# A change to a kernel

A Trainium2 kernel in raw Bass. Each change is traced through the code before it is run; then its result is given, and at the end why.

## The inputs

From the reference program:

~~~python
kernel_name = 'mk_xattn_ffn_d1_seqx_r4_265f0b'
~~~

The reference program's inputs, by name, type and shape:

~~~text
x: float32 [8, 112, 512]
ctx_512: float32 [8, 375, 128]
L0_xattn_Wq: float32 [512, 512]
L0_xattn_Wkv_expand: float32 [1024, 128]
L0_xattn_Wout: float32 [512, 512]
L0_ffn_gate_weight: float32 [8, 512]
L0_ffn_gate_up_weights: float32 [8, 704, 512]
L0_ffn_down_weights: float32 [8, 512, 352]
L0_ffn_shared_gate_up: float32 [1408, 512]
L0_ffn_shared_down: float32 [512, 704]
~~~

## The kernel

This version passes the check below. Parts that the changes do not touch are left out, as marked.

~~~python
import numpy as np
import concourse.bass as bass
from concourse import mybir
from concourse.alu_op_type import AluOpType as ALU
ACT = mybir.ActivationFunctionType
F32 = mybir.dt.float32
U32 = mybir.dt.uint32
I32 = mybir.dt.int32
F32R = mybir.dt.float32r
AX = mybir.AxisListType
P = 128
LN_EPS = 1e-5
MASKED = -3.0e38
class SbufMap:
    def __init__(self, nc):
        self.nc = nc
        self.at = -(-nc.sbuf_base // 32) * 32
    def region(self, nbytes):
        start, self.at = self.at, self.at + -(-nbytes // 32) * 32
        assert self.at <= self.nc.sbuf_usable_end, self.at
        return start
    def tensor(self, name, shape, dtype=F32):
        return self.inside([self.region(4 * int(np.prod(shape[1:]))), None], name, shape, dtype)
    def inside(self, cursor, name, shape, dtype=F32):
        nbytes = -(-4 * int(np.prod(shape[1:])) // 32) * 32
        t = self.nc.alloc_sbuf_tensor_at(name, shape, dtype, offset=cursor[0])
        cursor[0] += nbytes
        assert cursor[1] is None or cursor[0] <= cursor[1], name
        return t
def build(nc, x, ctxT, wqT, wkvT, woT, gateT, guT, dnT, sguT, sdnT, out):
    NB, SQ, H = x.shape
    L = ctxT.shape[0]
    C = H // P
    HD = 32
    NH = H // HD
    R = P // HD
    E = guT.shape[0]
    F = dnT.shape[1]
    FS = sdnT.shape[0]
    T = NB * SQ
    TOPK = 2
    NT = (TOPK * T + E * (P - 1)) // P
    BLK = 4
    NBLK = NB // BLK
    W = BLK * SQ
    NX = T // P
    XB = (BLK, NX - BLK)
    X0 = (0, BLK)
    XC = tuple(slice(X0[t] * P, (X0[t] + XB[t]) * P) for t in range(NBLK))
    WX = tuple(n * P for n in XB)
    RING = 2 * P
    assert NX * P == T and NX == 7
    FK = [(k, min(P, F - k)) for k in range(0, F, P)]
    FSK = [(k, min(P, FS - k)) for k in range(0, FS, P)]
    NJ = len(FSK)
    SCALE = float(np.float32(1.0) / np.sqrt(np.float32(HD)))
    assert L == P and NT == 21 and NB == 8 and R == 4
    m = SbufMap(nc)
    GU, DN = C * 2 * F, len(FK) * H
# ... lines 60 to 68 left out
    def loaded_and_split(cursor, name, shape):
        at = cursor[0]
        raw = m.inside(cursor, name, shape)
        lo = nc.alloc_sbuf_tensor_at(name + "_lo", shape, F32R, offset=at)
        return raw, (m.inside(cursor, name + "_hi", shape, F32R), lo)
    w_gate, w_gate2 = loaded_and_split(small, "w_gate", [P, C, E])
# ... lines 75 to 86 left out
    SD_BUF = (0, 1, 2, 0, 2, 1)
# ... lines 88 to 93 left out
    w_o, w_o2 = loaded_and_split(att, "w_o", [P, C, H])
    ctx, ctx2 = loaded_and_split(att, "ctx", [P, NB, SQ])
    mask = m.inside(att, "mask", [SQ, C, SQ])
# ... lines 97 to 100 left out
    qT = m.inside(att, "qT", [P, C, T])
    kT = [m.inside(att, f"kT{i}", [P, C, W]) for i in range(NBLK)]
    v_sb = m.inside(att, "v_sb", [SQ, H])
    score_at = [sg_end, shared_end - 2 * 4 * 2 * H]
    RP = 2
# ... lines 106 to 112 left out
    x2T = (nc.alloc_sbuf_tensor_at("x2T_hi", [P, C, T], F32R, offset=x2T_at),
           nc.alloc_sbuf_tensor_at("x2T_lo", [P, C, T], F32R, offset=wq_at))
    keep = [att[0], wq_at]
    keep_from = keep[0]
    XW = H + 8
# ... lines 118 to 155 left out
    before = sb("before", [P, NX + 1, E])
# ... lines 157 to 171 left out
    bank = [nc.alloc_psum_tensor(f"bank{i}", [P, 512], F32) for i in range(8)]
    S = bank[0:4]
    A, B, CC, D = bank[4:8]
    xs_dram = nc.dram_tensor("xs_dram", [NT * P, XW], F32, kind="Internal")
    def ring_parts(b):
        at = b * SQ % RING
        first = min(SQ, RING - at)
        parts = [(slice(at, at + first), slice(0, first))]
        if first < SQ:
            parts.append((slice(0, SQ - first), slice(first, SQ)))
        return parts
    names = (
        "x0 x0b xrest wq wkv wo wgate ctx0 ctx1 wsg0 wsg1 wsd0 wsd1 wsd2 we we_late "
        "const zt sel zero "
        "ctx_hi ctx_lo wkv_hi wkv_lo wkv_lo2 wq_hi wq_lo wq_lo2 wo_hi wo_lo wg_hi wg_lo wsg_hi wsg_lo wsd_hi wsd_lo "
        "bs1 st1 rs1a rs1b xn T1 xnT_hi xnT_lo Q QT K KT V Vs "
        "pmask S ms mask exp rr prob prob3 PT probT O oT_hi oT_lo "
        "op x1 bs2 st2 rs2a rs2b x2n T2 x2T_hi x2T_lo "
        "lgT lgs lg rt rtc lexp trip rank rk pos scat1 w2 scat2 tok ysum0 dest "
        "sg ssil sact sact_hi sact_lo sdn sres "
        "xin Tx xs_hi xs_lo gu_hi gu_lo dn_hi dn_lo eg esil eact Ta aT_hi aT_lo aT edn_split edn ey yst").split()
    s = {n: nc.alloc_semaphore(f"s_{n}") for n in names}
    with nc.Block() as block:
        @block.sync
        def _(sp):
            tiles_of = lambda dram, n0, n1: dram[n0 * P:n1 * P, :].rearrange("(n p) d -> p n d", p=P)
            x_rows = x.rearrange("b q d -> (b q) d")
            def load_ctx(k):
                at = slice(k * BLK, (k + 1) * BLK)
                sp.dma_start(ctx[:, at, :], ctxT[:, at, 0:SQ]).then_inc(s[f"ctx{k}"], 16)
            load_ctx(0)
            sp.dma_start(xres[:, 0, :], x_rows[0:P, :]).then_inc(s["x0"], 16)
            sp.dma_start(w_kv[:, :], wkvT).then_inc(s["wkv"], 16)
            sp.dma_start(xres[:, 1:BLK, :], tiles_of(x_rows, 1, BLK)).then_inc(s["x0b"], 16)
            sp.dma_start(w_q[:, :, :], wqT.rearrange("(c p) d -> p c d", p=P)).then_inc(s["wq"], 16)
            sp.dma_start(xres[:, BLK:NX, :], tiles_of(x_rows, BLK, NX)).then_inc(s["xrest"], 16)
            load_ctx(1)
            sp.dma_start(w_o[:, :, :], woT.rearrange("(c p) d -> p c d", p=P)).then_inc(s["wo"], 16)
            sp.dma_start(w_gate[:, :, :], gateT).then_inc(s["wgate"], 16)
            def load_sg(j):
                k, w = FSK[j]
                for n in range(2):
                    sp.dma_start(w_sg[j % 2][:, :, n * w:(n + 1) * w], sguT[:, :, n * FS + k:n * FS + k + w])\
                        .then_inc(s[f"wsg{j % 2}"], 16)
            def load_sd(j):
                k, w = FSK[j]
                sp.dma_start(w_sd[SD_BUF[j]][0:w, :], sdnT[k:k + w, :]).then_inc(s[f"wsd{SD_BUF[j]}"], 16)
            for j in range(2):
                load_sg(j)
                load_sd(j)
            sp.wait_ge(s["zt"], 2)
            sp.dma_start(xs_dram[:, :].rearrange("(n p) d -> p n d", p=P),
                         no_row[:, :].unsqueeze(1).to_broadcast([P, NT, XW])).then_inc(s["zero"], 16)
            sp.dma_start(out[T:T + P, :], no_row[:, 0:H]).then_inc(s["ysum0"], 16)
            def load_gu(e, sem):
                sp.dma_start(w_gu[:, e * GU:(e + 1) * GU], guT[e].rearrange("p c f -> p (c f)")).then_inc(sem, 16)
            def load_dn(e, sem):
                k2 = F // P * P
                at = w_dn[:, e * DN:(e + 1) * DN].rearrange("p (k d) -> p k d", d=H)
                sp.dma_start(at[:, 0:k2 // P, :],
                             dnT[e, 0:k2, :].rearrange("(k p) d -> p k d", p=P)).then_inc(sem, 16)
                sp.dma_start(at[0:F - k2, k2 // P, :], dnT[e, k2:F, :]).then_inc(sem, 16)
            sp.wait_ge(s["op"], NX)
            def next_sg(j):
                sp.wait_ge(s["sg"], NBLK * (j - 1))
                load_sg(j)
            def next_sd(j):
                if j >= 3:
                    sp.wait_ge(s["sdn"], NX * (SD_BUF.index(SD_BUF[j]) + 1))
                load_sd(j)
            def load_x(i):
                sp.dma_start(xs_in[:, 0:H], xs_dram[bass.ds(i * P, P), 0:H]).then_inc(s["xin"], 16)
# ... lines 244 to 273 left out
            def start_sum(n0, n1):
                sp.dma_start(tiles_of(out, n0, n1), xres[:, n0:n1, :]).then_inc(s["ysum0"], 16)
# ... lines 276 to 287 left out
        def _(pool):
            cnt = [0]
            def own(ins):
                cnt[0] += 1
                ins.then_inc(s["sel"], 1)
                pool.wait_ge(s["sel"], cnt[0])
# ... lines 294 to 299 left out
            pool.iota(no_row[:, H:H + 1].bitcast(I32), [[0, 1]], base=T, channel_multiplier=1).then_inc(s["zt"], 1)
            own(pool.memset(mask[:, :, :], 0.0))
            pool.affine_select(out=mask[:, :, :], in_=mask[:, :, :], compare_op=ALU.is_ge, fill=MASKED, base=0,
                               pattern=[[0, C], [-1, SQ]], channel_multiplier=1).then_inc(s["const"], 1)
            pool.wait_ge(s["const"], 3)
            def normalised(b, r):
                pool.wait_ge(s["rr"], R * b + r + 1)
                pool.tensor_tensor(prob[r][:, :, :], prob[r][:, :, :],
                                   rrow[:, r, :].unsqueeze(2).to_broadcast([SQ, C, SQ]), ALU.mult)\
                    .then_inc(s["prob3"], 1)
            def rstd(n, stats, var, rs, mv, own_sem, done):
                pool.wait_ge(s[stats], n + 1)
                pool.tensor_scalar(var[:, n, :], mv[:, n, 1:2], LN_EPS, 1.0, ALU.add, ALU.mult).then_inc(s[own_sem], 1)
                pool.wait_ge(s[own_sem], n + 1)
                pool.tensor_tensor(rs[:, n, :], var[:, n, :], minus_half[:, :], ALU.pow).then_inc(s[done], 1)
# ... lines 315 to 324 left out
            for n in range(BLK, NX):
                rstd(n, "st1", var1, rstd1, mv1, "rs1a", "rs1b")
            pool.wait_ge(s["wo"], 16)
            pool.tensor_copy(w_o2[0][:, :, :], w_o[:, :, :]).then_inc(s["wo_hi"], 1)
            pool.wait_ge(s["wo_hi"], 1)
            pool.tensor_tensor(w_o2[1][:, :, :], w_o[:, :, :], w_o2[0][:, :, :].bitcast(F32), ALU.subtract)\
# ... lines 331 to 358 left out
            def scatter(k, sem):
                for n in range(NX):
                    pool.indirect_dma_start(
                        out=xs_dram[:, :], out_offset=bass.IndirectOffsetOnAxis(ap=slot_i[:, k, n:n + 1], axis=0),
                        in_=x2n[:, n, :], in_offset=None).then_inc(s[sem], 16)
            scatter(0, "scat1")
            pool.wait_ge(s["scat1"], 16 * NX)
# ... lines 366 to 370 left out
            for i in range(NT):
# ... lines 372 to 374 left out
                pool.indirect_dma_start(
                    out=out[:, :], out_offset=bass.IndirectOffsetOnAxis(ap=dest[:, i, 0:1], axis=0),
                    in_=y_sb[i % 2][:, :], in_offset=None, compute_op=ALU.add).then_inc(s["yst"], 16)
        @block.tensor
        def _(pe):
            def transposes(dst, src):
                for c in range(C):
                    ins = pe.transpose(dst[:, c * P:(c + 1) * P], src[:, c * P:(c + 1) * P], ident[:, :])
                return ins
            def product(dst, terms, start=True, stop=True, first=0, last=None):
                passes = [(a[i], b[j]) for a, b in terms for i, j in ((1, 0), (0, 1), (0, 0))]
                for n, (a, b) in list(enumerate(passes))[first:last]:
                    ins = pe.matmul(dst, a, b, start=start and n == 0, stop=stop and n == len(passes) - 1)
                return ins
            def both(pair, *at):
                return tuple(t[at] for t in pair)
            every = slice(None)
            def t1(n, bank_):
                pe.wait_ge(s["xn"], n + 1)
                transposes(bank_, xn[n % 2]).then_inc(s["T1"], 1)
            def q_proj(k, j, bank_):
                product(bank_[:, 0:WX[k]], [(both(w_q2, every, c, slice(j * P, (j + 1) * P)), both(xnT[k], every, c, every))
                                        for c in range(C)]).then_inc(s["Q"], 1)
            def k_proj(k, j, bank_):
                product(bank_[:, 0:W], [(both(w_kv2, every, slice(j * P, (j + 1) * P)),
                                         both(ctx2, every, slice(k * BLK, (k + 1) * BLK), every))]).then_inc(s["K"], 1)
            def v_proj(n):
                product(A[0:SQ, :], [(both(ctx2, every, n, every), both(w_kv2, every, slice(H, 2 * H)))])\
                    .then_inc(s["V"], 1)
            def out_proj(n, first, last):
                pe.wait_ge(s["oT_hi"], n + 2)
                pe.wait_ge(s["oT_lo"], n + 2)
                at = n * P % RING
                ins = product(D[:, :], [(both(oT, every, c, slice(at, at + P)), both(w_o2, every, c, every))
                                        for c in range(C)], first=first, last=last)
                if last == 3 * C:
                    ins.then_inc(s["op"], 1)
            def t2(n):
                pe.wait_ge(s["x2n"], n + 1)
                transposes(B, x2n[:, n, :]).then_inc(s["T2"], 1)
            def scores(b):
                k, cols, q_cols = b // BLK, slice(b % BLK * SQ, (b % BLK + 1) * SQ), slice(b * SQ, (b + 1) * SQ)
                pe.wait_ge(s["QT"], C * (k + 1))
                pe.wait_ge(s["KT"], C * (k + 1))
                if b == 0:
                    pe.wait_ge(s["pmask"], 2)
                else:
                    pe.wait_ge(s["exp"], R * (b - 1) + RP)
                for r in range(RP):
                    pe.matmul(S[r][0:SQ, 0:C * SQ], ident_r[:, :], mask_r[:, :, :], start=True, stop=False)
                order = [(r, c) for c in range(C) for r in range(R)]
                for r, c in sorted(order) if b == 0 else order:
                    rows = slice(HD * r, HD * (r + 1))
                    ins = pe.matmul(S[r][0:SQ, c * SQ:(c + 1) * SQ], qT[rows, c, q_cols], kT[k][rows, c, cols],
                                    start=r >= RP, stop=r >= RP or c == C - 1)
                    if c == C - 1:
                        ins.then_inc(s["S"], 1)
            def shared_gu(j, t, halves=(0, 1)):
                k, w = FSK[j]
                n = NBLK * j + t
                dst = (S[2 * t], S[2 * t + 1])
                if t == 0 and halves[0] == 0:
                    pe.wait_ge(s["wsg_hi"], j + 1)
                    pe.wait_ge(s["wsg_lo"], j + 1)
                if j >= 1:
                    pe.wait_ge(s["sact"], n - NBLK + 1)
                for h in halves[0:-(-2 * w // P)]:
                    ins = product(dst[h][:, 0:WX[t]], [(both(w_sg2[j % 2], every, c, slice(h * P, (h + 1) * P)),
                                                    both(x2T, every, c, XC[t])) for c in range(C)])
                if halves[-1] == 1:
                    ins.then_inc(s["sg"], 1)
            def keep_busy(banks, times):
                with pe.Fori(0, times):
                    for b in banks:
                        pe.transpose(b[:, 0:P], ident[:, :], ident[:, :])
            pe.wait_ge(s["const"], 1)
            keep_busy((A, B, CC, D), 6)
            t1(0, S[0])
            for what in ("ctx_hi", "ctx_lo", "wkv_hi", "wkv_lo"):
                pe.wait_ge(s[what], 1)
            k_proj(0, 0, bank[4])
            for j in range(1, C):
                k_proj(0, j, bank[4 + j])
                t1(j, S[j])
            pe.wait_ge(s["xnT_lo"], 2)
            keep_busy(S[0:2], 5)
            for what, value in (("wq_hi", 2), ("wq_lo", 1), ("wq_lo2", 1), ("xnT_hi", BLK), ("xnT_lo", BLK)):
                pe.wait_ge(s[what], value)
            for j in range(C):
                pe.wait_ge(s["KT"], j + 1)
                q_proj(0, j, bank[4 + j])
                if BLK + j < NX:
                    t1(BLK + j, S[j])
            pe.wait_ge(s["wkv_lo2"], 1)
            pe.wait_ge(s["QT"], C - 1)
            v_proj(0)
            pe.wait_ge(s["ctx_hi"], 2)
            pe.wait_ge(s["ctx_lo"], 2)
            k_proj(1, 0, CC)
            pe.wait_ge(s["xnT_hi"], NX)
            pe.wait_ge(s["xnT_lo"], NX)
            scores(0)
            q_proj(1, 0, D)
            def fill(j):
                q_proj(1, j, D)
                k_proj(1, j, CC)
            def fill_next(b):
                pe.wait_ge(s["QT"], C + b + 1)
                pe.wait_ge(s["KT"], C + b + 1)
                if b >= 1:
                    pe.wait_ge(s["oT_hi"], b)
                    pe.wait_ge(s["oT_lo"], b)
                fill(b + 1)
            for b in range(NB):
                if b + 1 < NB:
                    pe.wait_ge(s["mask"], R * (b + 1))
                    scores(b + 1)
                else:
                    pe.wait_ge(s["mask"], R * NB)
                    pe.wait_ge(s["x2T_hi"], BLK)
                    pe.wait_ge(s["x2T_lo"], BLK)
                    shared_gu(0, 0, (0,))
                if 1 <= b < C - 1:
                    fill_next(b)
                if b >= 3:
                    t2(b - 3)
                for r in range(R):
                    if r == 2 and b == 0:
                        fill_next(0)
                    if r == 1 and b >= 2:
                        pe.wait_ge(s["QT"], C * NBLK if b >= C - 1 else C + b + 2)
                        if b >= 3:
                            pe.wait_ge(s["x1"], b - 2)
                        if b == 2:
                            pe.wait_ge(s["wo_hi"], 1)
                            pe.wait_ge(s["wo_lo"], 1)
                        out_proj(b - 2, 0, 7)
                    if r == 3 and b >= 2:
                        out_proj(b - 2, 7, 9)
                    if r < RP:
                        pe.wait_ge(s["prob"], RP * b + r + 1)
                    else:
                        pe.wait_ge(s["prob3"], (R - RP) * b + r - RP + 1)
                    if r == 0:
                        pe.wait_ge(s["Vs"], b + 1)
                    if r == 1 and b >= 3:
                        pe.wait_ge(s["x2T_hi"], b - 2)
                        pe.wait_ge(s["x2T_lo"], b - 2)
                    if r >= 2:
                        pe.wait_ge(s["probT"], R * b + r - 1)
                    for c in range(C):
                        ins = pe.transpose((A, B)[r % 2][0:SQ, c * SQ:(c + 1) * SQ], prob[r][:, c, :],
                                           ident[0:SQ, 0:SQ])
                    ins.then_inc(s["PT"], 1)
                if b >= 2:
                    out_proj(b - 2, 9, 3 * C)
                pe.wait_ge(s["KT"], C * NBLK if b >= C - 1 else C + b + 2)
                for h in range(NH):
                    r, c = h % R, h // R
                    if c == 0:
                        pe.wait_ge(s["probT"], R * b + r + 1)
                    ins = pe.matmul(CC[HD * r:HD * (r + 1), c * SQ:(c + 1) * SQ], v_sb[:, h * HD:(h + 1) * HD],
                                    probT[r][:, c, :], start=True, stop=True)
                ins.then_inc(s["O"], 1)
                if b + 1 < NB:
                    v_proj(b + 1)
            shared_gu(0, 0, (1,))
            t2(NX - 2)
            pe.wait_ge(s["x1"], NX - 1)
            out_proj(NX - 1, 0, 3 * C)
            def t_x(i):
                pe.wait_ge(s["xin"], 16 * i + 16)
                for c in range(C):
                    ins = pe.transpose(S[2][:, c * P:(c + 1) * P], xs_in[:, c * P:(c + 1) * P], ident[:, :])
                ins.then_inc(s["Tx"], 1)
            out_bank = (B, CC, D, A)
            def shared_down(j, t):
                k, w = FSK[j]
                pe.wait_ge(s["wsd_hi"], j + 1)
                pe.wait_ge(s["wsd_lo"], j + 1)
                pe.wait_ge(s["sact_hi"], NBLK * j + t + 1)
                pe.wait_ge(s["sact_lo"], NBLK * j + t + 1)
                for i in range(XB[t]):
                    if t > 0:
                        pe.wait_ge(s["sres"], NX * j + i + 1)
                    elif j > 0:
                        pe.wait_ge(s["sres"], NX * (j - 1) + i + 1 + (BLK if i < XB[1] else 0))
                    if i == BLK - 1 and j == 0:
                        pe.wait_ge(s["rt"], 1)
                    if i == BLK - 1 and j == 1:
                        pe.wait_ge(s["rk"], 2)
                    product(out_bank[i][:, :], [(both(act_s2[t], slice(0, w), slice(i * P, (i + 1) * P)),
                                                 both(w_sd2[SD_BUF[j]], slice(0, w), every))]).then_inc(s["sdn"], 1)
            def logits(t):
                product((CC, D)[t][0:E, 0:WX[t]], [(both(w_gate2, every, c, every), both(x2T, every, c, XC[t]))
                                                   for c in range(C)]).then_inc(s["lgT"], 1)
            pe.wait_ge(s["oT_lo"], NB)
            pe.wait_ge(s["wg_hi"], 1)
            pe.wait_ge(s["wg_lo"], 1)
            logits(0)
            pe.wait_ge(s["x2T_hi"], NX - 1)
            pe.wait_ge(s["x2T_lo"], NX - 1)
            t2(NX - 1)
            shared_gu(1, 0, (0,))
            pe.wait_ge(s["x2T_hi"], NX)
            pe.wait_ge(s["x2T_lo"], NX)
            shared_gu(0, 1)
            pe.wait_ge(s["x1"], NX)
            logits(1)
            shared_gu(1, 0, (1,))
            pe.wait_ge(s["lgs"], NBLK)
            for n in range(NX):
                ins = pe.transpose(A[:, n * E:(n + 1) * E], lgT[:, n * P:(n + 1) * P], ident[0:E, 0:E])
            ins.then_inc(s["lg"], 1)
            shared_down(0, 0)
            shared_gu(1, 1)
            shared_down(0, 1)
            shared_gu(2, 0)
            pe.wait_ge(s["trip"], 1)
            pe.wait_ge(s["sres"], BLK)
# ... lines 595 to 598 left out
            shared_down(1, 0)
            shared_gu(2, 1)
            shared_down(1, 1)
            for j in range(3, NJ):
                shared_gu(j, 0)
                shared_down(j - 1, 0)
                shared_gu(j, 1)
                shared_down(j - 1, 1)
            shared_down(NJ - 1, 0)
# ... lines 608 to 610 left out
            def gate_up(i, chunks=range(C)):
                pe.wait_ge(s["xs_hi"], i + 1)
                pe.wait_ge(s["xs_lo"], i + 1)
                for c in chunks:
                    pe.wait_ge(s["gu_hi"], C * i + c + 1)
                    pe.wait_ge(s["gu_lo"], C * i + c + 1)
                    for n, (x_, w_) in enumerate(((0, 1), (0, 0), (1, 0))):
                        for dst, f0 in ((S[0], 0), (S[1], F)):
                            ins = pe.matmul(dst[:, 0:F], xsT[x_][:, c, :], gu2[w_][:, c, f0:f0 + F],
                                            start=c == 0 and n == 0, stop=c == C - 1 and n == 2)
                    ins.then_inc(s["eg"], 1)
            def expert(i):
                return pe.value_load(eid[0:1, bass.ds(i, 1)], min_val=0, max_val=E - 1)
            def down(i, e):
                pe.wait_ge(s["aT_hi"], i + 1)
                pe.wait_ge(s["aT_lo"], i + 1)
                pe.wait_ge(s["dn_hi"], i + 1)
                pe.wait_ge(s["dn_lo"], i + 1)
                product(A[:, :], [(both(actT_split, every, every), both(dn2, every, every))], stop=False).then_inc(s["edn_split"], 1)
                pe.wait_ge(s["aT"], i + 1)
                for k, (_, w) in list(enumerate(FK))[1:]:
                    ins = pe.matmul(A[:, :], actT_plain[0:w, k - 1, :], w_dn[0:w, bass.ds(e * DN + k * H, H)],
                                    start=False, stop=k == len(FK) - 1)
                ins.then_inc(s["edn"], 1)
            def t_act(i):
                pe.wait_ge(s["eact"], i + 1)
                for k, (f0, w) in enumerate(FK):
                    ins = pe.transpose((S[3] if k == 0 else B)[0:w, k * P:(k + 1) * P], act_e[:, f0:f0 + w], ident[:, :])
                ins.then_inc(s["Ta"], 1)
# ... lines 640 to 666 left out
        def _(act):
            def copy_out(dst, src, sem):
                act.activation(dst, src, ACT.Copy).then_inc(s[sem], 1)
            def as_chunks(b, w=SQ, p=P):
                return b[0:p, 0:C * w].rearrange("p (c q) -> p c q", c=C)
            def hi(dst, src, sem):
                copy_out(dst, src, sem)
            def put_xnT(n, bank_):
                act.wait_ge(s["T1"], n + 1)
                at = n % BLK * P
                hi(xnT[n // BLK][0][:, :, at:at + P], as_chunks(bank_, P), "xnT_hi")
            def put_qT(k, j, bank_):
                act.wait_ge(s["Q"], C * k + j + 1)
                act.activation(qT[:, j, XC[k]], bank_[:, 0:WX[k]], ACT.Copy, scale=SCALE).then_inc(s["QT"], 1)
            def put_kT(k, j, bank_):
                act.wait_ge(s["K"], C * k + j + 1)
                copy_out(kT[k][:, j, :], bank_[:, 0:W], "KT")
            def put_v(n):
                act.wait_ge(s["V"], n + 1)
                copy_out(v_sb[:, :], A[0:SQ, :], "Vs")
            def put_x2T(n):
                act.wait_ge(s["T2"], n + 1)
                hi(x2T[0][:, :, n * P:(n + 1) * P], as_chunks(B, P), "x2T_hi")
            def sg_hi(j):
                act.wait_ge(s[f"wsg{j % 2}"], 32 * (j // 2 + 1))
                w2 = 2 * FSK[j][1]
                hi(w_sg2[j % 2][0][:, :, 0:w2], w_sg[j % 2][:, :, 0:w2], "wsg_hi")
            def sd_hi(j):
                act.wait_ge(s[f"wsd{SD_BUF[j]}"], 16 * SD_BUF[0:j + 1].count(SD_BUF[j]))
                w = FSK[j][1]
                hi(w_sd2[SD_BUF[j]][0][0:w, :], w_sd[SD_BUF[j]][0:w, :], "wsd_hi")
            def exps(b, r):
                act.wait_ge(s["mask"], R * b + r + 1)
                if b >= 1:
                    act.wait_ge(s["PT"], R * (b - 1) + r + 1)
                for c in range(C):
                    src = S[r][0:SQ, c * SQ:(c + 1) * SQ] if r < RP else score[r][:, c, :]
                    ins = act.activation(prob[r][:, c, :], src, ACT.Exp, bias=negmax[:, r, c:c + 1],
                                         accum_out=rowsum[:, r, c:c + 1])
                ins.then_inc(s["exp"], 1)
            def put_pT(b, r):
                act.wait_ge(s["PT"], R * b + r + 1)
                copy_out(probT[r][:, :, :], as_chunks((A, B)[r % 2], p=SQ), "probT")
            def put_oT(b):
                parts = ring_parts(b)
                for n, (to, of) in enumerate(parts):
                    ins = act.activation(oT[0][:, :, to], as_chunks(CC)[:, :, of], ACT.Copy)
                ins.then_inc(s["oT_hi"], 1)
            def ctx_hi(k):
                act.wait_ge(s[f"ctx{k}"], 16)
                at = slice(k * BLK, (k + 1) * BLK)
                hi(ctx2[0][:, at, :], ctx[:, at, :], "ctx_hi")
            ctx_hi(0)
            act.wait_ge(s["wkv"], 16)
            hi(w_kv2[0][:, :], w_kv[:, :], "wkv_hi")
            put_xnT(0, S[0])
            put_kT(0, 0, bank[4])
            act.wait_ge(s["wq"], 16)
            for j in range(1, C):
                if j <= 2:
                    at = slice((2 - j) * C // 2, (3 - j) * C // 2)
                    hi(w_q2[0][:, at, :], w_q[:, at, :], "wq_hi")
                put_kT(0, j, bank[4 + j])
                put_xnT(j, S[j])
            ctx_hi(1)
            for j in range(C):
                put_qT(0, j, bank[4 + j])
                if BLK + j < NX:
                    put_xnT(BLK + j, S[j])
            for r in range(R):
                exps(0, r)
            put_v(0)
            put_kT(1, 0, CC)
            put_qT(1, 0, D)
            for b in range(NB):
                if 1 <= b < C - 1:
                    put_qT(1, b + 1, D)
                    put_kT(1, b + 1, CC)
                if b >= 3:
                    put_x2T(b - 3)
                if b == 2:
                    act.wait_ge(s["wgate"], 16)
                    hi(w_gate2[0][:, :, :], w_gate[:, :, :], "wg_hi")
                put_pT(b, 0)
                if b == 0:
                    put_pT(b, 1)
                if b + 1 < NB:
                    exps(b + 1, 0)
                if b == 0:
                    put_qT(1, 1, D)
                    put_kT(1, 1, CC)
                for r in range(2 if b == 0 else 1, R):
                    put_pT(b, r)
                if b + 1 < NB:
                    exps(b + 1, 1)
                if b == NB - 1:
                    sg_hi(1)
                    sd_hi(1)
                act.wait_ge(s["O"], b + 1)
                put_oT(b)
                if b + 1 < NB:
                    put_v(b + 1)
                    exps(b + 1, 2)
                    exps(b + 1, 3)
                if b == 0:
                    sg_hi(0)
                    sd_hi(0)
            def shared_silu(j, t):
                w = FSK[j][1]
                act.wait_ge(s["sg"], NBLK * j + t + 1)
                act.activation(silu_s[t][0:w, :], S[2 * t][0:w, 0:WX[t]], ACT.Silu).then_inc(s["ssil"], 1)
            def shared_hi(j, t):
                w = FSK[j][1]
                n = NBLK * j + t
                if j >= 1:
                    act.wait_ge(s["sdn"], NX * (j - 1) + X0[t] + XB[t])
                act.wait_ge(s["sact"], n + 1)
                hi(act_s2[t][0][0:w, :], act_s[t][0:w, :], "sact_hi")
            def put_logits(t):
                act.wait_ge(s["lgT"], t + 1)
                copy_out(lgT[:, XC[t]], (CC, D)[t][0:E, 0:WX[t]], "lgs")
            put_x2T(NX - 2)
            shared_silu(0, 0)
            shared_hi(0, 0)
            put_x2T(NX - 1)
            put_logits(0)
            shared_silu(0, 1)
            shared_hi(0, 1)
            put_logits(1)
            sg_hi(2)
            shared_silu(1, 0)
            act.wait_ge(s["rt"], 1)
# ... lines 799 to 801 left out
            shared_hi(1, 1)
            sg_hi(3)
            sd_hi(2)
            for j in range(2, NJ):
                shared_silu(j, 0)
# ... lines 807 to 809 left out
                if j + 2 < NJ:
                    sg_hi(j + 2)
                if j + 1 < NJ:
                    sd_hi(j + 1)
            def xs_hi(i):
                act.wait_ge(s["Tx"], i + 1)
                hi(xsT[0][:, :, :], as_chunks(S[2], w=P), "xs_hi")
            def expert(i):
                return act.value_load(eid[0:1, i:i + 1], min_val=0, max_val=E - 1)
            def gu_hi(e, i, c, first=False):
                if not first:
                    act.wait_ge(s["eg"], C * (i - 1) + c + 1)
                hi(gu2[0][:, c, :], w_gu[:, bass.ds(e * GU + c * 2 * F, 2 * F)], "gu_hi")
            def dn_hi(e, i):
                if i >= 1:
                    act.wait_ge(s["edn_split"], i)
                hi(dn2[0][:, :], w_dn[:, bass.ds(e * DN, H)], "dn_hi")
            def silu(i):
                act.wait_ge(s["eg"], C * (i + 1))
                act.activation(silu_e[:, :], S[0][:, 0:F], ACT.Silu).then_inc(s["esil"], 1)
            def put_y(i):
                act.wait_ge(s["edn"], i + 1)
                if i >= 2:
                    act.wait_ge(s["yst"], 16 * (i - 1))
                act.activation(y_sb[i % 2][:, :], A[:, :], ACT.Copy, scale=dest[:, i, 1:2].bitcast(F32))\
                    .then_inc(s["ey"], 1)
            def put_actT(i):
                act.wait_ge(s["Ta"], i + 1)
                hi(actT_split[0][:, :], S[3][:, 0:P], "aT_hi")
                w = FK[-1][1]
                act.activation(actT_plain[:, 0, :], B[:, P:2 * P], ACT.Copy)
                act.activation(actT_plain[0:w, 1, :], B[0:w, 2 * P:3 * P], ACT.Copy).then_inc(s["aT"], 1)
# ... lines 842 to 871 left out
        def _(dve):
            def stats(n, bn, mv, own_sem, done):
                dve.bn_stats(bn[:, n, :], xres[:, n, :]).then_inc(s[own_sem], 1)
                dve.wait_ge(s[own_sem], n + 1)
                dve.bn_aggr(mv[:, n, :], bn[:, n, :]).then_inc(s[done], 1)
            def apply(n, dst, mv, rs, ready, done):
                dve.wait_ge(s[ready], n + 1)
                dve.tensor_scalar(dst, xres[:, n, :], mv[:, n, 0:1], rs[:, n, :],
                                  ALU.subtract, ALU.mult).then_inc(s[done], 1)
            def lo(parts, src, hi_sem, value, sem, at):
                dve.wait_ge(s[hi_sem], value)
                hi_, lo_ = (t[at] for t in parts)
                dve.tensor_tensor(lo_, src, hi_.bitcast(F32), ALU.subtract).then_inc(s[sem], 1)
            def as_chunks(b, w=SQ):
                return b[:, 0:C * w].rearrange("p (c q) -> p c q", c=C)
            def stats1(n):
                stats(n, bn1, mv1, "bs1", "st1")
            def apply1(n):
                if n >= 2:
                    dve.wait_ge(s["T1"], n - 1)
                apply(n, xn[n % 2][:, :], mv1, rstd1, "rs1b", "xn")
            def xnT_lo(n, bank_):
                at = n % BLK * P
                lo(xnT[n // BLK], as_chunks(bank_, P), "xnT_hi", n + 1, "xnT_lo", (slice(None), slice(None), slice(at, at + P)))
            def add_attention(n):
                dve.wait_ge(s["op"], n + 1)
                dve.tensor_tensor(xres[:, n, :], xres[:, n, :], D[:, :], ALU.add).then_inc(s["x1"], 1)
                dve.wait_ge(s["x1"], n + 1)
                stats(n, bn2, mv2, "bs2", "st2")
            def apply2(n):
                apply(n, x2n[:, n, 0:H], mv2, rstd2, "rs2b", "x2n")
            def x2T_lo(n):
                lo(x2T, as_chunks(B, P), "x2T_hi", n + 1, "x2T_lo", (slice(None), slice(None), slice(n * P, (n + 1) * P)))
            def sg_lo(j):
                at = (slice(None), slice(None), slice(0, 2 * FSK[j][1]))
                lo(w_sg2[j % 2], w_sg[j % 2][at], "wsg_hi", j + 1, "wsg_lo", at)
            def sd_lo(j):
                at = (slice(0, FSK[j][1]), slice(None))
                lo(w_sd2[SD_BUF[j]], w_sd[SD_BUF[j]][at], "wsd_hi", j + 1, "wsd_lo", at)
            def masked(b, r):
                dve.wait_ge(s["S"], R * b + r + 1)
                scores = S[r][0:SQ, 0:C * SQ].rearrange("p (c k) -> p c k", c=C)
                if r >= RP:
                    dve.tensor_tensor(score[r][:, :, :], scores, mask[:, :, :], ALU.add).then_inc(s["ms"], 1)
                    dve.wait_ge(s["ms"], (R - RP) * b + r - RP + 1)
                    scores = score[r][:, :, :]
                dve.tensor_reduce(negmax[:, r, :], scores, AX.X, ALU.max, negate=True).then_inc(s["mask"], 1)
            def normalised(b, r):
                dve.wait_ge(s["exp"], R * b + r + 1)
                dve.reciprocal(rrow[:, r, :], rowsum[:, r, :]).then_inc(s["rr"], 1)
                if r >= RP:
                    return
                dve.wait_ge(s["rr"], R * b + r + 1)
                dve.tensor_tensor(prob[r][:, :, :], prob[r][:, :, :],
                                  rrow[:, r, :].unsqueeze(2).to_broadcast([SQ, C, SQ]), ALU.mult)\
                   .then_inc(s["prob"], 1)
            whole = slice(None)
            def oT_lo(b):
                dve.wait_ge(s["oT_hi"], b + 1)
                for to, of in ring_parts(b):
                    ins = dve.tensor_tensor(oT[1][:, :, to], as_chunks(CC)[:, :, of], oT[0][:, :, to].bitcast(F32), ALU.subtract)
                ins.then_inc(s["oT_lo"], 1)
            dve.wait_ge(s["x0"], 16)
            stats1(0)
            def ctx_lo(k):
                dve.wait_ge(s[f"ctx{k}"], 16)
                at = slice(k * BLK, (k + 1) * BLK)
                lo(ctx2, ctx[:, at, :], "ctx_hi", k + 1, "ctx_lo", (whole, at, whole))
            ctx_lo(0)
            apply1(0)
            dve.wait_ge(s["wkv"], 16)
            keys = slice(0, H)
            lo(w_kv2, w_kv[:, keys], "wkv_hi", 1, "wkv_lo", (whole, keys))
            dve.wait_ge(s["x0b"], 16)
            stats1(1)
            stats1(2)
            apply1(1)
            xnT_lo(0, S[0])
            stats1(3)
            apply1(2)
            xnT_lo(1, S[1])
            apply1(3)
            dve.wait_ge(s["wq"], 16)
            half = slice(0, C // 2)
            lo(w_q2, w_q[:, half, :], "wq_hi", 2, "wq_lo", (whole, half, whole))
            for n in range(2, BLK):
                xnT_lo(n, S[n])
            dve.wait_ge(s["const"], 3)
            dve.tensor_copy(ident_r[:, :], ident[0:SQ, 0:SQ]).then_inc(s["pmask"], 1)
            dve.tensor_copy(mask_r[:, :, :], mask[:, :, :]).then_inc(s["pmask"], 1)
            ctx_lo(1)
            dve.wait_ge(s["xrest"], 16)
            stats1(BLK)
            for n in range(BLK, NX):
                if n + 1 < NX:
                    stats1(n + 1)
                apply1(n)
                if n > BLK:
                    xnT_lo(n - 1, S[n - 1 - BLK])
            xnT_lo(NX - 1, S[NX - 1 - BLK])
            for r in range(R):
                masked(0, r)
            for r in range(R):
                normalised(0, r)
            for b in range(NB):
                for r in range(R):
                    if b + 1 < NB:
                        masked(b + 1, r)
                    if b >= 4 and r == 0 or b == 3 and r == 1:
                        x2T_lo(b - 3)
                if b == 2:
                    lo(w_gate2, w_gate[:, :, :], "wg_hi", 1, "wg_lo", (whole, whole, whole))
                if b >= 2:
                    add_attention(b - 2)
                if b + 1 < NB:
                    normalised(b + 1, 0)
                    normalised(b + 1, 1)
                if b >= 2:
                    apply2(b - 2)
                oT_lo(b)
                if b + 1 < NB:
                    normalised(b + 1, 2)
                    normalised(b + 1, 3)
                if b == 0:
                    sg_lo(0)
                    sd_lo(0)
                if b == NB - 1:
                    sg_lo(1)
                    sd_lo(1)
            add_attention(NX - 1)
            x2T_lo(NX - 2)
            apply2(NX - 1)
            def shared_act(j, t):
                k, w = FSK[j]
                n = NBLK * j + t
                dve.wait_ge(s["ssil"], n + 1)
                if j >= 1:
                    dve.wait_ge(s["sdn"], NX * (j - 1) + X0[t] + XB[t])
                up = S[2 * t + 1][0:w, 0:WX[t]] if 2 * w > P else S[2 * t][w:2 * w, 0:WX[t]]
                dve.tensor_tensor(act_s[t][0:w, :], up, silu_s[t][0:w, :], ALU.mult).then_inc(s["sact"], 1)
                lo(act_s2[t], act_s[t][0:w, :], "sact_hi", n + 1, "sact_lo", (slice(0, w), whole))
            def add_shared(j, t, first=0, last=None):
                for i in range(XB[t])[first:last]:
                    n = X0[t] + i
                    dve.wait_ge(s["sdn"], NX * j + n + 1)
                    dve.tensor_tensor(xres[:, n, :], xres[:, n, :], (B, CC, D, A)[i][:, :], ALU.add)\
                       .then_inc(s["sres"], 1)
            cnt = [0]
            def link(ins):
                cnt[0] += 1
                ins.then_inc(s["rtc"], 1)
                dve.wait_ge(s["rtc"], cnt[0])
            def over_e(v):
                return v.unsqueeze(2).to_broadcast([P, NX, E])
            def pick(p, top, first, oh):
                link(dve.tensor_reduce(top, p[:, :, :], AX.X, ALU.max))
                link(dve.tensor_tensor(eq[:, :, :], p[:, :, :], over_e(top), ALU.is_equal))
                link(dve.tensor_tensor(cand[:, :, :], eq[:, :, :], down8[:, :, :], ALU.mult))
                link(dve.tensor_reduce(first[:, :], cand[:, :, :], AX.X, ALU.max))
                link(dve.tensor_tensor(oh[:, :, :], down8[:, :, :], over_e(first[:, :]), ALU.is_equal))
            shared_act(0, 0)
            x2T_lo(NX - 1)
            shared_act(0, 1)
            sg_lo(2)
            dve.wait_ge(s["lg"], 1)
            dve.wait_ge(s["const"], 4)
# ... lines 1038 to 1043 left out
            link(dve.reciprocal(lrec[:, :], lsum[:, :]))
            link(dve.tensor_tensor(prb[:, :, :], pexp[:, :, :], over_e(lrec[:, :]), ALU.mult))
            pick(prb, weight, first1, oh1)
            link(dve.scalar_tensor_tensor(out=prb2[:, :, :], in0=oh1[:, :, :], scalar=-2.0, in1=prb[:, :, :],
                                          op0=ALU.mult, op1=ALU.add))
            pick(prb2, second_w[:, :], first2, oh2)
            link(dve.tensor_tensor(picked[:, 0:NX, :], oh1[:, :, :], oh2[:, :, :], ALU.add))
# ... lines 1051 to 1058 left out
            shared_act(1, 1)
            sg_lo(3)
            sd_lo(2)
            dve.wait_ge(s["rank"], 2)
            dve.tensor_copy(rank[:, :, :], A[:, 0:NX * E].rearrange("p (n e) -> p n e", e=E)).then_inc(s["rk"], 1)
# ... lines 1064 to 1068 left out
            link(dve.tensor_tensor(tilesb[:, :, :], tiles[:, :].unsqueeze(1).to_broadcast([P, E, E]),
                                   below[:, :, :], ALU.mult))
            link(dve.tensor_reduce(base[:, :], tilesb[:, :, :], AX.X, ALU.add))
            link(dve.scalar_tensor_tensor(out=slot[:, :, :], in0=base[:, :].unsqueeze(1).to_broadcast([P, NX, E]),
                                          scalar=float(P), in1=rank[:, :, :],
                                          op0=ALU.mult, op1=ALU.add))
            link(dve.tensor_tensor(slot1[:, :, :], slot[:, :, :], oh1[:, :, :], ALU.mult))
            link(dve.tensor_tensor(slot2[:, :, :], slot[:, :, :], oh2[:, :, :], ALU.mult))
            with nc.allow_low_precision(reason="slots are whole numbers under 2^24, exact in both types"):
                dve.tensor_reduce(slot_i[:, 0, :], slot1[:, :, :], AX.X, ALU.add).then_inc(s["pos"], 1)
# ... lines 1079 to 1081 left out
            link(dve.tensor_reduce(eid_f[:, :], started[:, :, :], AX.X, ALU.add))
            dve.tensor_scalar(eid[:, :], eid_f[:, :], -1.0, None, ALU.add).then_inc(s["pos"], 1)
            for j in range(2, NJ):
                for t in range(NBLK):
# ... lines 1086 to 1092 left out
            def xs_lo(i):
                lo(xsT, as_chunks(S[2], P), "xs_hi", i + 1, "xs_lo", (whole, whole, whole))
            def expert(i):
                return dve.value_load(eid[0:1, i:i + 1], min_val=0, max_val=E - 1)
            def gu_lo(e, i, c):
                lo(gu2, w_gu[:, bass.ds(e * GU + c * 2 * F, 2 * F)], "gu_hi", C * i + c + 1, "gu_lo", (whole, c, whole))
            def dn_lo(e, i):
                lo(dn2, w_dn[:, bass.ds(e * DN, H)], "dn_hi", i + 1, "dn_lo", (whole, whole))
            def expert_act(i):
                dve.wait_ge(s["esil"], i + 1)
                dve.tensor_tensor(act_e[:, :], S[1][:, 0:F], silu_e[:, :], ALU.mult).then_inc(s["eact"], 1)
            def aT_lo(i):
                lo(actT_split, S[3][:, 0:P], "aT_hi", i + 1, "aT_lo", (whole, whole))
# ... lines 1106 to 1126 left out
def kernel(x, ctx_512, L0_xattn_Wq, L0_xattn_Wkv_expand, L0_xattn_Wout, L0_ffn_gate_weight,
# ... lines 1128 to 1130 left out
    def by_rows(w):
        t = np.swapaxes(np.asarray(w), -1, -2)
        t = t.reshape(*t.shape[:-2], t.shape[-2] // P, P, t.shape[-1])
        return np.swapaxes(t, -3, -2)
# ... lines 1135 to 1148 left out
    args = [nc.dram_tensor(n, a.shape, F32, kind="ExternalInput").ap() for n, a in arrays.items()]
    tokens, width = x.shape[0] * x.shape[1], x.shape[2]
    out = nc.dram_tensor("out", [tokens + P, width], F32, kind="ExternalOutput").ap()
# ... lines 1152 to 1155 left out
~~~

## The check

Each version is built for the chip and then run in the instruction-level simulator with its race detector on. The run must end, and the outputs must be finite and agree with the reference within bounds. A version can fail by a data race, a semaphore race, a deadlock, NaN or inf, wrong values, a read of memory that it has not written, or a refusal by the build. The simulator fills memory that was never written with NaN and refuses most reads of bytes that still belong to an earlier tile.

## Change 1, to the kernel above

~~~diff
--- before.py
+++ after.py
@@ -206,8 +206,6 @@
             sp.dma_start(w_q[:, :, :], wqT.rearrange("(c p) d -> p c d", p=P)).then_inc(s["wq"], 16)
             sp.dma_start(xres[:, BLK:NX, :], tiles_of(x_rows, BLK, NX)).then_inc(s["xrest"], 16)
             load_ctx(1)
-            sp.dma_start(w_o[:, :, :], woT.rearrange("(c p) d -> p c d", p=P)).then_inc(s["wo"], 16)
-            sp.dma_start(w_gate[:, :, :], gateT).then_inc(s["wgate"], 16)
             def load_sg(j):
                 k, w = FSK[j]
                 for n in range(2):
@@ -216,9 +214,12 @@
             def load_sd(j):
                 k, w = FSK[j]
                 sp.dma_start(w_sd[SD_BUF[j]][0:w, :], sdnT[k:k + w, :]).then_inc(s[f"wsd{SD_BUF[j]}"], 16)
-            for j in range(2):
-                load_sg(j)
-                load_sd(j)
+            load_sg(0)
+            load_sd(0)
+            sp.dma_start(w_o[:, :, :], woT.rearrange("(c p) d -> p c d", p=P)).then_inc(s["wo"], 16)
+            sp.dma_start(w_gate[:, :, :], gateT).then_inc(s["wgate"], 16)
+            load_sg(1)
+            load_sd(1)
             sp.wait_ge(s["zt"], 2)
             sp.dma_start(xs_dram[:, :].rearrange("(n p) d -> p n d", p=P),
                          no_row[:, :].unsqueeze(1).to_broadcast([P, NT, XW])).then_inc(s["zero"], 16)
@@ -468,12 +469,12 @@
             pe.wait_ge(s["wkv_lo2"], 1)
             pe.wait_ge(s["QT"], C - 1)
             v_proj(0)
+            scores(0)
             pe.wait_ge(s["ctx_hi"], 2)
             pe.wait_ge(s["ctx_lo"], 2)
             k_proj(1, 0, CC)
             pe.wait_ge(s["xnT_hi"], NX)
             pe.wait_ge(s["xnT_lo"], NX)
-            scores(0)
             q_proj(1, 0, D)
             def fill(j):
                 q_proj(1, j, D)
@@ -489,16 +490,14 @@
                 if b + 1 < NB:
                     pe.wait_ge(s["mask"], R * (b + 1))
                     scores(b + 1)
-                else:
-                    pe.wait_ge(s["mask"], R * NB)
-                    pe.wait_ge(s["x2T_hi"], BLK)
-                    pe.wait_ge(s["x2T_lo"], BLK)
-                    shared_gu(0, 0, (0,))
                 if 1 <= b < C - 1:
                     fill_next(b)
-                if b >= 3:
-                    t2(b - 3)
                 for r in range(R):
+                    if r == 1 and b == NB - 1:
+                        pe.wait_ge(s["mask"], R * NB)
+                        pe.wait_ge(s["x2T_hi"], BLK)
+                        pe.wait_ge(s["x2T_lo"], BLK)
+                        shared_gu(0, 0, (0,))
                     if r == 2 and b == 0:
                         fill_next(0)
                     if r == 1 and b >= 2:
@@ -517,9 +516,9 @@
                         pe.wait_ge(s["prob3"], (R - RP) * b + r - RP + 1)
                     if r == 0:
                         pe.wait_ge(s["Vs"], b + 1)
-                    if r == 1 and b >= 3:
-                        pe.wait_ge(s["x2T_hi"], b - 2)
-                        pe.wait_ge(s["x2T_lo"], b - 2)
+                    if r == 1 and b >= 4:
+                        pe.wait_ge(s["x2T_hi"], b - 3)
+                        pe.wait_ge(s["x2T_lo"], b - 3)
                     if r >= 2:
                         pe.wait_ge(s["probT"], R * b + r - 1)
                     for c in range(C):
@@ -536,9 +535,13 @@
                     ins = pe.matmul(CC[HD * r:HD * (r + 1), c * SQ:(c + 1) * SQ], v_sb[:, h * HD:(h + 1) * HD],
                                     probT[r][:, c, :], start=True, stop=True)
                 ins.then_inc(s["O"], 1)
+                if b >= 3:
+                    t2(b - 3)
                 if b + 1 < NB:
                     v_proj(b + 1)
             shared_gu(0, 0, (1,))
+            pe.wait_ge(s["x2T_hi"], NX - 2)
+            pe.wait_ge(s["x2T_lo"], NX - 2)
             t2(NX - 2)
             pe.wait_ge(s["x1"], NX - 1)
             out_proj(NX - 1, 0, 3 * C)
@@ -733,17 +736,18 @@
                 put_qT(0, j, bank[4 + j])
                 if BLK + j < NX:
                     put_xnT(BLK + j, S[j])
+                if j == 1:
+                    sg_hi(0)
+                if j == 2:
+                    sd_hi(0)
+            put_v(0)
             for r in range(R):
                 exps(0, r)
-            put_v(0)
-            put_kT(1, 0, CC)
-            put_qT(1, 0, D)
+                if r == 0:
+                    put_kT(1, 0, CC)
+                if r == 2:
+                    put_qT(1, 0, D)
             for b in range(NB):
-                if 1 <= b < C - 1:
-                    put_qT(1, b + 1, D)
-                    put_kT(1, b + 1, CC)
-                if b >= 3:
-                    put_x2T(b - 3)
                 if b == 2:
                     act.wait_ge(s["wgate"], 16)
                     hi(w_gate2[0][:, :, :], w_gate[:, :, :], "wg_hi")
@@ -752,9 +756,6 @@
                     put_pT(b, 1)
                 if b + 1 < NB:
                     exps(b + 1, 0)
-                if b == 0:
-                    put_qT(1, 1, D)
-                    put_kT(1, 1, CC)
                 for r in range(2 if b == 0 else 1, R):
                     put_pT(b, r)
                 if b + 1 < NB:
@@ -764,13 +765,13 @@
                     sd_hi(1)
                 act.wait_ge(s["O"], b + 1)
                 put_oT(b)
+                if b >= 3:
+                    put_x2T(b - 3)
                 if b + 1 < NB:
-                    put_v(b + 1)
+                    if b >= 2:
+                        put_v(b + 1)
                     exps(b + 1, 2)
                     exps(b + 1, 3)
-                if b == 0:
-                    sg_hi(0)
-                    sd_hi(0)
             def shared_silu(j, t):
                 w = FSK[j][1]
                 act.wait_ge(s["sg"], NBLK * j + t + 1)
@@ -926,6 +927,15 @@
                                   rrow[:, r, :].unsqueeze(2).to_broadcast([SQ, C, SQ]), ALU.mult)\
                    .then_inc(s["prob"], 1)
             whole = slice(None)
+            def put_qT(j):
+                dve.wait_ge(s["Q"], C + j + 1)
+                dve.tensor_scalar(qT[:, j, XC[1]], D[:, 0:WX[1]], SCALE, None, ALU.mult).then_inc(s["QT"], 1)
+            def put_kT(j):
+                dve.wait_ge(s["K"], C + j + 1)
+                dve.tensor_copy(kT[1][:, j, :], CC[:, 0:W]).then_inc(s["KT"], 1)
+            def put_v(n):
+                dve.wait_ge(s["V"], n + 1)
+                dve.tensor_copy(v_sb[:, :], A[0:SQ, :]).then_inc(s["Vs"], 1)
             def oT_lo(b):
                 dve.wait_ge(s["oT_hi"], b + 1)
                 for to, of in ring_parts(b):
@@ -969,6 +979,8 @@
                 if n > BLK:
                     xnT_lo(n - 1, S[n - 1 - BLK])
             xnT_lo(NX - 1, S[NX - 1 - BLK])
+            sg_lo(0)
+            sd_lo(0)
             for r in range(R):
                 masked(0, r)
             for r in range(R):
@@ -977,8 +989,9 @@
                 for r in range(R):
                     if b + 1 < NB:
                         masked(b + 1, r)
-                    if b >= 4 and r == 0 or b == 3 and r == 1:
-                        x2T_lo(b - 3)
+                if b < C - 1:
+                    put_qT(b + 1)
+                    put_kT(b + 1)
                 if b == 2:
                     lo(w_gate2, w_gate[:, :, :], "wg_hi", 1, "wg_lo", (whole, whole, whole))
                 if b >= 2:
@@ -989,12 +1002,13 @@
                 if b >= 2:
                     apply2(b - 2)
                 oT_lo(b)
+                if b >= 3:
+                    x2T_lo(b - 3)
                 if b + 1 < NB:
+                    if b < 2:
+                        put_v(b + 1)
                     normalised(b + 1, 2)
                     normalised(b + 1, 3)
-                if b == 0:
-                    sg_lo(0)
-                    sd_lo(0)
                 if b == NB - 1:
                     sg_lo(1)
                     sd_lo(1)
~~~

### Trace

1. The hunks, in order.
 - SP queue: `load_sg(0)`, `load_sd(0)` move ahead of the `w_o`, `w_gate` loads (wsg0, wsd0, wo, wgate).
 - PE prologue: `scores(0)` moves above the ctx waits, `k_proj(1, 0, CC)` and the `xnT_hi`/`xnT_lo` >= NX waits (banks S[0..3]).
 - PE loop: the last `shared_gu(0, 0, (0,))` moves to r == 1; `t2(b - 3)` moves behind the O matmuls (bank B); x2T waits are shifted by one; a wait precedes `t2(NX - 2)`.
 - ACT: `sg_hi(0)`, `sd_hi(0)` move into the Q loop; `put_v(0)` precedes the exps; `put_kT(1, 0)`, `put_qT(1, 0)` go between exps; later qT/kT copies and v 1, 2 leave ACT; `put_x2T` follows `put_oT`.
 - DVE: new `put_qT`, `put_kT`, `put_v`; `sg_lo(0)`, `sd_lo(0)` precede `masked(0, r)`; `x2T_lo` follows `oT_lo`.

2. Sizes. R = 4 gives P / HD = 4. NX = 7 gives T = 896, SQ = 112, W = 448. `bank` is 512 wide and `v_proj` fills A with H columns. The uses of `D[:, :]` as an H-wide row give H = 512 and C = 4. WX = (512, 384).

3. SP hunk. No wait stands between these loads, so only the issue order changes. wsg0 still receives two increments of 16 before `sg_hi(0)` waits for 32. Each load keeps its semaphore. Nothing breaks here.

4. PE prologue: who still reads S[0..2] when `scores(0)` writes them? During the Q loop PE issues `t1(4, S[0])`, `t1(5, S[1])`, `t1(6, S[2])`. ACT reads these banks in `put_xnT(4..6)`, and DVE reads them in `xnT_lo(4..6)` through `lo(xnT[...], as_chunks(bank_, P), "xnT_hi", n + 1, "xnT_lo", ...)`. Before the change, `pe.wait_ge(s["xnT_lo"], NX)` stood before `scores(0)` and covered the DVE reads. It now stands after.

5. The waits left before the first write in `scores(0)` are wkv_lo2 >= 1, QT >= 3, then inside: QT >= 4, KT >= 4, pmask >= 2.
 - QT = 4 comes from ACT's `put_qT(0, 3)`. In ACT's strict FIFO that follows `put_xnT(4)`, `(5)`, `(6)`, so the ACT reads are covered.
 - pmask = 2 comes from DVE's copy to `mask_r`, which precedes `ctx_lo(1)` and all of `xnT_lo(4..6)`. It covers none of them.
 - KT = 4 comes from ACT in the earlier loop and covers none of them.

6. Indirect orders through DVE. The DVE sequence is: stats1(4); stats1(5), apply1(4); stats1(6), apply1(5), `xnT_lo(4)`; apply1(6), `xnT_lo(5)`; `xnT_lo(6)`. PE's `t1(6)` waits xn >= 7, which apply1(6) raises. Thus `xnT_lo(4)` on S[0] precedes it in DVE's FIFO, but `xnT_lo(5)` on S[1] and `xnT_lo(6)` on S[2] come after. `xnT_lo(6)` even requires xnT_hi >= 7, which ACT reaches only after `t1(6)`. ACT then goes through `sd_hi(0)`, a DMA wait, and `put_qT(0, 3)`, with no wait on DVE. PE can pass QT >= 4 without any sign that `xnT_lo(6)` has run.

7. Could wkv_lo2 carry the order? Its producer is in omitted lines. If it is the Pool code before the printed `for n in range(BLK, NX): rstd(...)`, a wait there for xnT_lo = 7 would be circular, because apply1(4) needs those rstd results. The printed code shows no other route, though the left-out producer cannot be read directly.

8. The write itself: `for r in range(RP): pe.matmul(S[r][0:SQ, 0:C * SQ], ident_r..., start=True...)` writes partitions 0-111, columns 0-447 of S[1]. The r = 2 products write S[2] likewise. `xnT_lo` reads 128 partitions and 512 columns of the same banks. The Trainium skill's PSUM page states that a TensorE write and a VectorE access to one bank × quadrant collide without arbitration. The bytes also overlap: a late `xnT_lo(6)` would subtract hi parts from scores. This is an unordered write after read.

9. Does the ordering of `v_proj(0)` or the later waits help? `v_proj(0)` writes A, read by `put_qT(0, 0)`, covered by QT >= 3. The xnT waits that follow guard `q_proj(1, 0, D)` and what comes after it, not `scores(0)`. The finding in step 8 stands.

10. QT and KT now have two incrementing engines. ACT brings QT to 5 with `put_qT(1, 0)`. DVE's sixth needs Q >= 6 from `q_proj(1, 1)`, inside `fill_next(0)`, which first waits QT >= 5 and KT >= 5. KT follows the same chain. Values 7 and 8 follow QT >= 6 and 7. The increments are ordered.

11. Vs: ACT gives 1, DVE gives 2 and 3, ACT gives 4 onward. `v_proj(1)` follows the PE wait Vs >= 1, and `v_proj(3)` follows Vs >= 3. No mixed increment can meet a wait. DVE reads of A, CC and D in fp32 into SBUF are legal, each with one PSUM input.

12. Deadlock, trip b = 0. ACT's exps(0, 0) precedes `put_kT(1, 0)`; it needs only masked(0, 0), hence `scores(0)`, which is issued earlier. `scores(1)` needs mask >= 4 and exp >= 2. DVE runs masked(1, 0..3), then waits Q >= 6; PE reaches `fill_next(0)` after prob >= 2, already produced by normalised(0, 0..1). `sg_lo(0)` needs wsg_hi = 1, from ACT in the Q loop. No cycle appears.

13. Middle trip b = 4: PT at r == 1 writes B after x2T_hi/lo >= 1, that is after `t2(0)` issued at the end of b = 3 was consumed. `t2(1)` follows the O matmuls, whose probT waits up to 20 free B. At b = 7, r == 1, `shared_gu` needs x2T >= 4, and `t2(3)` ran at the end of b = 6. The tail waits x2T >= 5 before `t2(5)`; `t2(4)` and its copies lie in b = 7. These all hold.

14. Early `sg_hi(0)` and `sd_hi(0)` write hi buffers whose placement is in left-out lines; whether they overlap anything live cannot be told.

15. Weighing. The move of `scores(0)` above the xnT_lo >= 7 wait leaves PE writes to S[1] and S[2] unordered with DVE reads in `xnT_lo(5)` and `xnT_lo(6)`. It occurs in the prologue, before anything else that looks doubtful. The long `q_proj(0, 3)` may hide it in time, but order by timing alone is not a semaphore order. The forecast is a data race on a PSUM bank.

Verdict before the run: it fails with a data race (chance of passing: 8 in 100).

### Result

The version failed with a data race.

~~~text
PsumBankConflict: PSUM bank conflict (core 0): PE WRITE(bank1) and the earlier DVE READ(bank1) both use PSUM bank 1, partitions 0-31, and nothing orders them: the earlier instruction is DVE instruction #33 and engine PE is only synchronized with DVE instructions through #32.
Prior Instruction I-4160 : DVE TensorTensor wait:S[s_xnT_hi]>=6 out=[dt.float32r@xnT1_lo_98_set+128:[[1536, 128], [384, 4], [1, 128]]] in=[dt.float32@bank1_set:[[512, 128], [1, 512]], dt.float32@xnT1_hi_97_set+128:[[1536, 128], [384, 4], [1, 128]]] op=AluOpType.subtract  update:S[s_xnT_lo]++1
Current Instruction I-708 :  PE Matmult out=[dt.float32@bank1_set:[[512, 112], [1, 448]]] in=[dt.float32r@mask_r_105_set:[[448, 112], [1, 448]], dt.float32r@ident_r_106_set:[[112, 112], [1, 112]]] start_tensor_calc=True stop_tensor_calc=False tile_size=(128, 128) tile_position=(0, 0) 
~~~

## Trying a fix

Steps 4 to 8 found this. The PE Matmult is the `mask_r` product of `scores(0)` on S[1], bank1. DVE #33, `xnT_lo(5)`, waits xnT_hi >= 6; PE is ordered only through #32. The wait xnT_lo >= NX must precede `scores(0)`, covering S[2] too.

~~~diff
--- before.py
+++ after.py
@@ -470,4 +470,5 @@
             pe.wait_ge(s["QT"], C - 1)
             v_proj(0)
+            pe.wait_ge(s["xnT_lo"], NX)
             scores(0)
             pe.wait_ge(s["ctx_hi"], 2)
@@ -475,5 +476,4 @@
             k_proj(1, 0, CC)
             pe.wait_ge(s["xnT_hi"], NX)
-            pe.wait_ge(s["xnT_lo"], NX)
             q_proj(1, 0, D)
             def fill(j):
~~~

The wait for seven `xnT_lo` increments orders every DVE read of S[0], S[1] and S[2] before `scores(0)`, and still precedes `q_proj(1, 0, D)`. Those subtractions need only `t1`, ACT copies and Pool results, none behind `scores(0)`, so no cycle appears. The shared QT, KT and Vs counts and bank B hold when recounted. The remaining risk is the left-out placement of the early `sg_hi(0)` and `sd_hi(0)` buffers. Chance of passing: 82 in 100.

The patched version passed the check.

The pass confirms that moving the `xnT_lo` wait cures the race in the simulator; the patched version was not run on a chip. `scores(0)` no longer overlaps `xnT_lo(5)` and `xnT_lo(6)`, and `k_proj(1, 0, CC)` queues behind it. The rest of the change stays, no hunk tested alone. The forecast's "need only `t1`, ACT copies and Pool results" is false: DVE also waits for `xrest`, a load independent of `scores(0)`.

## Why change 1 failed

The deciding rule is on the Trainium skill's PSUM page: two engines' accesses to one PSUM bank × quadrant must be ordered by a semaphore, whatever columns they touch. Before the change, the wait for seven `xnT_lo` increments stood above `scores(0)` and gave that order for S[0..2].

A chip is exposed too: the bytes overlap, and the skill page says such a collision raises an error and mostly gives the colliding read wrong data. Whether the two accesses would overlap in time there was not tested.

The trace in hindsight. Steps 4 to 6 decided it and hold; step 6 named the exact boundary. The message confirms the pair on bank 1. The S[2] pair of step 8 is not reported, but the same wait orders it.

Step 7 guessed at the left-out producer of wkv_lo2; "nothing orders them" settles that it carries no order. Step 14 rested on left-out placement; the patched version keeps the early `sg_hi(0)` and `sd_hi(0)` and passes the check. No second fault was named, and the pass supports steps 10 to 13 in the simulator.

To carry over. When a matmul group moves earlier past a wait, list every other engine that still reads or writes its target PSUM banks and find a remaining wait, direct or through another engine, that covers each access. Here QT covered the ACT readers but not the DVE readers of the same banks.
